# A change to a kernel

A Trainium2 kernel in Tile for eight cores. Each change is traced through the code before it is run; then its result is given, and at the end why.

## The inputs

From the reference program:

~~~python
kernel_name = 'mk_recurrent_d1_jaxref_r4_507147'
~~~

The reference program's inputs, by name, type and shape, before any split over the cores:

~~~text
L0_attn_x: bfloat16 [8, 1024, 256]
L0_attn_input_weights: bfloat16 [256, 256]
L0_attn_xis: bfloat16 [256]
L0_attn_proj_matrix: bfloat16 [256, 256]
L0_ffn_w1_w: bfloat16 [1024, 256]
L0_ffn_w1_s: bfloat16 [1024]
L0_ffn_w2_w: bfloat16 [1024, 256]
L0_ffn_w2_s: bfloat16 [1024]
L0_ffn_h1_w: bfloat16 [1024, 1024]
L0_ffn_h1_s: bfloat16 [1024]
L0_ffn_h2_w: bfloat16 [1024, 1024]
L0_ffn_h2_s: bfloat16 [1024]
L0_ffn_w3_w: bfloat16 [256, 1024]
L0_ffn_w3_s: bfloat16 [256]
~~~

## The kernel

This version passes the check below.

~~~python
import math
import concourse.bass as bass
from concourse import mybir
from concourse.libnrt import logical_to_physical_core_id
from concourse.masks import make_identity
from concourse.replica_groups import get_dma_mask_from_physical
BF = mybir.dt.bfloat16
F32 = mybir.dt.float32
ACT = mybir.ActivationFunctionType
ALU = mybir.AluOpType
ET = mybir.EngineType
CORES = ("core_a", "core_b", "hbm")
CHUNKS = [[0, 1], [2, 3], [4], [5], [6], [7]]
XI = [[0, 1, 2, 3], [4, 6, 5, 7]]
A11, A12, NA22, S1, S2, S3, S4 = range(7)
def input_shard_spec():
    return {
        "L0_attn_x": (CORES, None, None),
        "L0_ffn_h1_w": (("core_a", "core_b"), "hbm"),
        "L0_ffn_h2_w": (("core_a", "core_b"), "hbm"),
        "L0_ffn_h2_s": (("core_a", "core_b"),),
        "L0_ffn_w3_w": (None, CORES),
        "L0_attn_input_weights": (CORES, None),
    }
def kernel(tc, ins, outs):
    nc = tc.nc
    x, out = ins["L0_attn_x"], outs[0]
    w1, w2 = ins["L0_ffn_w1_w"], ins["L0_ffn_w2_w"]
    h1w, h2w, w3 = ins["L0_ffn_h1_w"], ins["L0_ffn_h2_w"], ins["L0_ffn_w3_w"]
    xis = ins["L0_attn_xis"]
    V, G, S, PE = nc.vector, nc.gpsimd, nc.scalar, nc.tensor
    with (
        tc.sbuf_pool(name="const", bufs=1) as cp,
        tc.sbuf_pool(name="work", bufs=2) as wp,
        tc.psum_pool(name="ps", bufs=8) as pp,
    ):
        def ps_f32():
            return pp.tile([128, 512], F32, name="ps", tag="ps")
        def ps_bf():
            return pp.tile([128, 1024], BF, name="psb", tag="ps")
        def flat(ap):
            return ap.rearrange("p a b -> p (a b)")
        ident = cp.tile([128, 128], BF, name="ident")
        x_sb = cp.tile([128, 8, 256], BF, name="x_sb")
        w12_sb = cp.tile([128, 8, 512], BF, name="w12_sb", tag="hB0")
        w12v = w12_sb[:].rearrange("p (a b) n -> p a (b n)", a=4)
        w1_sb, w2_sb = (w12v[:, q, :].rearrange("p (t d) -> p t d", t=4) for q in (0, 1))
        w1T, w2T = (w12v[:, q, :].rearrange("p (k c) -> p k c", k=2) for q in (2, 3))
        wl_sb = cp.tile([128, 2, 128], BF, name="wl_sb")
        pj_sb = cp.tile([128, 512], BF, name="pj_sb")
        iw_sb = cp.tile([32, 256], BF, name="iw_sb")
        h1_sb = cp.tile([128, 1024], BF, name="h1_sb", tag="h1_sb")
        h2_sb = cp.tile([128, 1024], BF, name="h2_sb")
        w3_sb = cp.tile([128, 2, 128], BF, name="w3_sb")
        sca_sb = cp.tile([16, 128], BF, name="sca_sb")
        scb_sb = cp.tile([12, 128], BF, name="scb_sb")
        xis_bc = cp.tile([128, 256], BF, name="xis_bc")
        xv = x[0].rearrange("(p i) d -> p i d", i=8)
        w1v = w1.rearrange("(t p) d -> p t d", p=128)
        w2v = w2.rearrange("(t p) d -> p t d", p=128)
        nc.sync.dma_start(out=x_sb[:, 0:2, :], in_=xv[:, 0:2, :])
        S.dma_start(out=x_sb[:, 2:4, :], in_=xv[:, 2:4, :])
        nc.sync.dma_start(out=w1_sb[:, 0:4, :], in_=w1v[:, 0:4, :])
        S.dma_start(out=w2_sb[:, 0:4, :], in_=w2v[:, 0:4, :])
        S.dma_start(out=x_sb[:, 4:8, :], in_=xv[:, 4:8, :])
        pid = nc.sync.partition_id()
        for q, w in enumerate((w1, w2)):
            nc.sync.dma_start(out=wl_sb[:, q, :], in_=w[bass.ds((pid // 2) * 128 + 512, 128), bass.ds((pid % 2) * 128, 128)])
        nc.sync.dma_start(out=sca_sb[0:8, :], in_=ins["L0_ffn_w1_s"].rearrange("(t p) -> t p", p=128))
        nc.sync.dma_start(out=sca_sb[8:16, :], in_=ins["L0_ffn_w2_s"].rearrange("(t p) -> t p", p=128))
        def load_blocks(dst, src, bs=range(4)):
            sv = src.rearrange("(g c) (k b r) -> b c k g r", c=32, b=4, r=32)
            for b in bs:
                nc.sync.dma_start(
                    out=dst[32 * b : 32 * b + 32, :].rearrange("c (k g r) -> c k g r", r=32, k=sv.shape[2]),
                    in_=sv[b],
                )
        load_blocks(h1_sb, h1w)
        load_blocks(pj_sb, ins["L0_attn_proj_matrix"])
        nc.sync.dma_start(out=iw_sb[:], in_=ins["L0_attn_input_weights"][:, :])
        zero = cp.tile([128, 512], BF, name="zero", tag="zero")
        V.memset(zero[:], 0.0)
        make_identity(nc, ident[:])
        dummy = cp.tile([128, 1], F32, name="dummy")
        eps = cp.tile([128, 1], F32, name="eps")
        V.memset(eps[:], 1e-5)
        nmr = cp.tile([128, 4], F32, name="nmr")
        mhalf = cp.tile([128, 4], F32, name="mhalf")
        V.memset(mhalf[:], -0.5)
        S.activation(dummy[:], zero[:, 0:1], ACT.Sqrt)
        mineW = cp.tile([128, 256], BF, name="mineW")
        evW = cp.tile([128, 8, 256], BF, name="evW", tag="evW")
        pjT = cp.tile([128, 2, 256], BF, name="pjT")
        iwT = cp.tile([128, 2, 32], BF, name="iwT")
        mine = [cp.tile([128, 1792 + 320 * l], BF, name=f"mine{l}") for l in range(2)]
        ev = [cp.tile([128, 8, 1792 + 320 * l], BF, name=f"ev{l}") for l in range(2)]
        recv = [cp.tile([128, 7, 256 * len(c)], BF, name=f"recv{n}") for n, c in enumerate(CHUNKS)]
        sca = cp.tile([128, 16], F32, name="sca")
        scb = cp.tile([128, 12], F32, name="scb")
        bias2 = cp.tile([128, 2], F32, name="bias2")
        xn = cp.tile([128, 8, 512], BF, name="xn", tag="hB1")
        y_sb = [cp.tile([128, 256 * len(c)], BF, name=f"y{n}") for n, c in enumerate(CHUNKS)]
        xnT_all = cp.tile([128, 4, 512], BF, name="xnT", tag="xw")
        xnT = [xnT_all[:, 2 * g : 2 * g + 2, :] for g in range(2)]
        nbc = [cp.tile([128, 512], F32, name=f"nbc{g}", tag=f"nbc{g}") for g in range(2)]
        nhc = cp.tile([128, 2], F32, name="nhc")
        feat = [cp.tile([128, 2, 512], BF, name=f"feat{g}") for g in range(2)]
        s_sb = [cp.tile([128, 4, 256], BF, name=f"s{g}") for g in range(2)]
        hA = [cp.tile([128, 8, 512], BF, name=f"hA{g}", tag=f"hA{g}") for g in range(2)]
        def tr(ps_ap, in_ap):
            n = in_ap.shape[0]
            PE.transpose(ps_ap, in_ap, ident[:n, :n])
        mvs, rss = [], []
        sts = {}
        def ln_bn(t):
            sts[t] = wp.tile([128, 6], F32, name=f"st{t}", bufs=1)
            V.bn_stats(sts[t][:], x_sb[:, t, :])
        def ln_rstd(g, i0=0, i1=4, eng=S):
            if i0 == 0:
                mvs.append(cp.tile([128, 4, 2], F32, name=f"mv{g}"))
                rss.append(cp.tile([128, 4], F32, name=f"rs{g}"))
            for i in range(i0, i1):
                V.bn_aggr(mvs[g][:, i, :], sts[4 * g + i][:])
            if eng is S:
                S.activation(rss[g][:, i0:i1], mvs[g][:, i0:i1, 1], ACT.Sqrt, bias=eps[:])
            else:
                eng.tensor_scalar(rss[g][:, i0:i1], mvs[g][:, i0:i1, 1], 1e-5, None, ALU.add)
                eng.tensor_tensor(rss[g][:, i0:i1], rss[g][:, i0:i1], mhalf[:, i0:i1], ALU.pow)
        def ln_recip(g, i0=0, i1=4):
            V.reciprocal(rss[g][:, i0:i1], rss[g][:, i0:i1])
        def ln_norm(g, i, eng):
            mv, rs = mvs[g], rss[g]
            o, xi = xn[:, 4 * g + i, 0:256], x_sb[:, 4 * g + i, :]
            if eng is S:
                S.activation(o, xi, ACT.Identity, scale=rs[:, i : i + 1], bias=nmr[:, i : i + 1])
            else:
                eng.tensor_scalar(o, xi, mv[:, i, 0:1], rs[:, i : i + 1], ALU.subtract, ALU.mult)
        def xn_transpose(g, eng, i0=0, i1=4):
            n = i1 - i0
            ps = ps_bf()
            for i in range(n):
                for kt in range(2):
                    tr(ps[:, (kt * n + i) * 128 : (kt * n + i + 1) * 128],
                       xn[:, XI[g][i0 + i], kt * 128 : (kt + 1) * 128])
            o = xnT[g][:, :, i0 * 128 : i1 * 128]
            iv = ps[:, 0 : 256 * n].rearrange("p (a b) -> p a b", a=2)
            if eng is S:
                S.copy(o, iv)
            else:
                V.tensor_copy(o, iv)
        def w_transpose(src, dst):
            for h in range(2):
                ps = ps_bf()
                iv = ps[:, 0:512].rearrange("p (a b) -> p a b", a=2)
                for kt in range(2):
                    for i in range(2):
                        tr(iv[:, kt, i * 128 : (i + 1) * 128], src[:, 2 * h + i, kt * 128 : (kt + 1) * 128])
                S.copy(dst[:, :, 256 * h : 256 * h + 256], iv)
        def w_gather():
            ps = ps_bf()
            for q in range(2):
                tr(ps[:, q * 128 : (q + 1) * 128], wl_sb[:, q, :])
            V.tensor_copy(mineW[:], ps[:, 0:256])
            cc.remote_dma_broadcast_einops(evW[:], mineW[:], remote_sem=cc.sems[-1], repeat="R p f -> S p R f")
        raws = {}
        def h_transpose(l, src):
            ps = ps_bf()
            for k in range(4):
                for h in range(2):
                    o = (2 * k + h) * 128
                    tr(ps[:, o : o + 128], src[:, h, k * 128 : (k + 1) * 128])
            raws[l] = cp.tile([128, 1024], BF, name=f"raw{l}", tag="raw")
            V.tensor_copy(raws[l][:], ps[:])
        def h_pieces(l, eng):
            m = mine[l][:, 0:1792].rearrange("p (a b) -> p a b", a=7)
            def blkv(b):
                return m[:, b, :].rearrange("p (k c) -> p k c", k=2)
            rv = raws[l][:].rearrange("p (j c h r) -> p h c j r", j=2, c=2, h=2)
            a11, a12, a21, a22 = rv[:, 0, 0], rv[:, 0, 1], rv[:, 1, 0], rv[:, 1, 1]
            if l:
                eng.tensor_copy(blkv(A11), a11)
                eng.tensor_copy(blkv(A12), a12)
                eng.tensor_scalar(blkv(NA22), a22, -1.0, None, ALU.mult)
            else:
                S.copy(blkv(A11), a11)
                S.copy(blkv(A12), a12)
                S.mul(blkv(NA22), a22, -1.0)
            eng.tensor_tensor(blkv(S1), a21, a22, ALU.add)
            eng.tensor_tensor(blkv(S3), a11, a21, ALU.subtract)
            eng.tensor_tensor(blkv(S2), blkv(S1), a11, ALU.subtract)
            eng.tensor_tensor(blkv(S4), a12, blkv(S2), ALU.subtract)
        def stage1_mm(g, i):
            pab = ps_f32(), ps_f32()
            for q in range(2):
                for kt in range(2):
                    if i < 4:
                        w = (w1T, w2T)[q][:, kt, i * 128 : (i + 1) * 128]
                    else:
                        w = evW[:, 2 * i - 8 + kt, q * 128 : (q + 1) * 128]
                    PE.matmul(pab[q][:], w, xnT[g][:, kt, :], start=kt == 0, stop=kt == 1)
            return pab
        def stage1_half(i, pab, h):
            pab = pab or (ps_f32(), ps_f32())
            o = slice(256 * h, 256 * h + 256)
            for q in range(2):
                for kt in range(2):
                    PE.matmul(pab[q][:, o], (w1T, w2T)[q][:, kt, i * 128 : (i + 1) * 128], xnT[0][:, kt, o],
                              start=h == 0 and kt == 0, stop=kt == 1, skip_group_check=True)
            return pab
        def stage1_post(g, i, pab):
            pa, pb = pab
            sil = wp.tile([128, 512], F32, name="sil", bufs=2)
            S.activation(sil[:], pa[:], ACT.Silu, scale=sca[:, i : i + 1])
            V.scalar_tensor_tensor(hA[g][:, i, :], pb[:], sca[:, 8 + i : 9 + i], sil[:], ALU.mult, ALU.mult)
        def stage1_tile(g, i):
            stage1_post(g, i, stage1_mm(g, i))
        Ts = {}
        def t_tiles(key):
            Ts[key] = [wp.tile([128, 4, 256], BF, name=f"T{n}") for n in range(4)]
        def t_ops(key, src, k0):
            t1, t2, t3, t4 = (t[:, k0 : k0 + 2, :] for t in Ts[key])
            sv = src[:].rearrange("p (k h) n -> p h k n", h=2)[:, :, k0 : k0 + 2, :]
            b11, b12, b21, b22 = sv[:, 0, :, 0:256], sv[:, 0, :, 256:512], sv[:, 1, :, 0:256], sv[:, 1, :, 256:512]
            G.tensor_tensor(t1, b12, b11, ALU.subtract)
            G.tensor_tensor(t2, b22, t1, ALU.subtract)
            G.tensor_tensor(t3, b22, b12, ALU.subtract)
            G.tensor_tensor(t4, t2, b21, ALU.subtract)
        def unit(l, g, src, dst, key, ts, c0, w, fin=False, early=None, keep=None):
            n = len(ts)
            T1, T2, T3, T4 = (t[:, :, c0 : c0 + w] for t in Ts[key])
            sv = src[:].rearrange("p (k h) n -> p h k n", h=2)
            B11, B21 = sv[:, 0, :, c0 : c0 + w], sv[:, 1, :, c0 : c0 + w]
            B22 = sv[:, 1, :, 256 + c0 : 256 + c0 + w]
            P, Q, R, W = ps_f32(), ps_f32(), ps_f32(), ps_f32()
            e = ev[l][:, :, 0:1792].rearrange("p r (b k c) -> p r b k c", b=7, k=2)
            def mm(bank, blk, rhs, first, tis=None):
                for ti, t in enumerate(ts if tis is None else tis):
                    for kt in range(4):
                        PE.matmul(bank[:, ti * w : (ti + 1) * w], e[:, 2 * t + kt // 2, blk, kt % 2, :],
                                  rhs[:, kt, :], start=first and ti == 0 and kt == 0, stop=True,
                                  skip_group_check=True)
            def act(half, c, ap, tis=None):
                if l:
                    a, b = (0, n) if tis is None else (tis[0], tis[-1] + 1)
                    o = dst[:].rearrange("p (k h) n -> p h k n", h=2)[:, half, ts[a] : ts[b - 1] + 1, c + c0 : c + c0 + w]
                    S.activation(o, ap[:, a * w : b * w].rearrange("p (k n) -> p k n", k=b - a), ACT.Gelu)
                    return
                for ti, t in enumerate(ts):
                    if tis is None or ti in tis:
                        j = 2 * t + half
                        S.activation(dst[:, j, c + c0 : c + c0 + w], ap[:, ti * w : (ti + 1) * w], ACT.Gelu,
                                     scale=scb[:, j : j + 1])
            m1 = wp.tile([128, 512], F32, name="m1", bufs=1)
            u2 = wp.tile([128, 512], F32, name="u2")
            u3 = keep or wp.tile([128, 512], F32, name="u3", bufs=1)
            c22 = wp.tile([128, 512], F32, name="c22", bufs=1)
            mm(P, A11, B11, True)
            if fin:
                S.copy(m1[:], P[:])
            else:
                V.tensor_copy(m1[:], P[:])
            mm(Q, S2, T2, True)
            V.tensor_tensor(u2[:], Q[:], m1[:], ALU.add)
            if early:
                early()
            if fin:
                yield
            mm(P, A12, B21, False)
            act(0, 0, P)
            yield
            mm(Q, S3, T3, False)
            V.tensor_tensor(u3[:], Q[:], m1[:], ALU.add)
            yield
            parts = [(0, 2), (2, 3), (3, 4)] if fin else [(0, n)]
            def q22():
                mm(R, S1, T1, True)
                V.tensor_tensor(c22[:], R[:], u3[:], ALU.add)
                act(1, 256, c22)
                if fin:
                    V.tensor_tensor(u2[:], R[:], u2[:], ALU.add)
            def q21():
                mm(W, NA22, T4, True)
                c = wp.tile([128, 512], F32, name="m1", bufs=1) if fin else u3
                V.tensor_tensor(c[:], W[:], u3[:], ALU.add)
                act(1, 0, c)
            (q21 if fin else q22)()
            yield
            if fin:
                q22()
            elif not keep:
                q21()
            yield
            for a, b in parts:
                r = ps_f32() if fin else R
                mm(r, S4, B22, fin, ts[a:b])
                for h in range(1 if fin else 2):
                    k = b - a if fin else (b - a) // 2
                    o = a + h * k
                    V.tensor_tensor(u2[:, o * w : (o + k) * w], r[:, h * k * w : (h + 1) * k * w],
                                    u2[:, o * w : (o + k) * w], ALU.add)
                    act(0, 256, u2, range(o, o + k))
                if fin:
                    yield
        def quarter_left():
            sl = cp.tile([128, 4, 2, 2, 128], BF, name="sl", tag="evW")
            a11, a12, a21, a22 = quarter_blocks()
            V.tensor_tensor(sl[:, 0], a21, a22, ALU.add)
            V.tensor_tensor(sl[:, 1], sl[:, 0], a11, ALU.subtract)
            V.tensor_tensor(sl[:, 2], a11, a21, ALU.subtract)
            V.tensor_tensor(sl[:, 3], a12, sl[:, 1], ALU.subtract)
            return sl
        def quarter_blocks():
            e = ev[0][:, :, NA22 * 256 : NA22 * 256 + 256].rearrange(
                "p (i t j) (k c) -> p i j t k c", i=2, t=2, k=2)
            return e[:, 0, 0], e[:, 0, 1], e[:, 1, 0], e[:, 1, 1]
        def quarter_right(key, eng):
            tl = cp.tile([128, 4, 2, 128], BF, name="tl", tag="h1_sb")
            b11, b12, b21, b22 = quarter_tokens(key)
            eng.tensor_tensor(tl[:, 0], b12, b11, ALU.subtract)
            eng.tensor_tensor(tl[:, 1], b22, tl[:, 0], ALU.subtract)
            eng.tensor_tensor(tl[:, 2], b22, b12, ALU.subtract)
            eng.tensor_tensor(tl[:, 3], tl[:, 1], b21, ALU.subtract)
            return tl
        def quarter_tokens(key):
            t4 = Ts[key][3]
            return [t4[:, 2 * k : 2 * k + 2, 128 * j : 128 * j + 128] for k in range(2) for j in range(2)]
        def quarters(dst, key, sl, tl, us, fill):
            a11, a12, a21, a22 = quarter_blocks()
            b11, b12, b21, b22 = quarter_tokens(key)
            ta = cp.tile([128, 512], F32, name="qa", tag="nbc1")
            tb = wp.tile([128, 512], F32, name="c22", bufs=1)
            m1, u2, u3 = ta[:, 0:256], ta[:, 256:512], tb[:, 0:256]
            def mm(bank, lhs, rhs, first):
                for t in range(2):
                    for k in range(2):
                        PE.matmul(bank[:, t * 128 : (t + 1) * 128], lhs[:, t, k, :], rhs[:, k, :],
                                  start=first and t == 0 and k == 0, stop=True, skip_group_check=True)
            def v(ap):
                return ap.rearrange("p (t n) -> p t n", t=2)
            def uq(i, j):
                return v(us[i][:])[:, :, 128 * j : 128 * j + 128]
            def act(i, j):
                for t in range(2):
                    o = 4 * i + 2 * t + 1
                    S.activation(dst[:, o, 128 * j : 128 * j + 128], uq(i, j)[:, t, :], ACT.Gelu, scale=scb[:, o : o + 1])
            X, Y, Z, W = ps_f32(), ps_f32(), ps_f32(), ps_f32()
            mm(X, a11, b11, True)
            S.copy(m1, X[:, 0:256])
            mm(Y, sl[:, 1], tl[:, 1], True)
            V.tensor_tensor(u2, Y[:, 0:256], m1, ALU.add)
            mm(Z, sl[:, 0], tl[:, 0], True)
            mm(W, a22, tl[:, 3], True)
            fill()
            mm(X, a12, b21, False)
            V.tensor_tensor(uq(0, 0), v(X[:, 0:256]), uq(0, 0), ALU.add)
            act(0, 0)
            mm(Y, sl[:, 2], tl[:, 2], False)
            V.tensor_tensor(u3, Y[:, 0:256], m1, ALU.add)
            V.tensor_tensor(uq(1, 1), v(u3), uq(1, 1), ALU.add)
            V.tensor_tensor(uq(1, 1), v(Z[:, 0:256]), uq(1, 1), ALU.add)
            act(1, 1)
            def rest():
                mm(Z, sl[:, 3], b22, False)
                V.tensor_tensor(uq(1, 0), v(u3), uq(1, 0), ALU.add)
                V.tensor_tensor(uq(1, 0), uq(1, 0), v(W[:, 0:256]), ALU.subtract)
                act(1, 0)
                V.tensor_tensor(uq(0, 1), v(u2), uq(0, 1), ALU.add)
                V.tensor_tensor(uq(0, 1), v(Z[:, 0:256]), uq(0, 1), ALU.add)
                act(0, 1)
            return rest
        def run_keep(*a, early, keep):
            u = unit(*a, early=early, keep=keep)
            for _ in range(4):
                next(u)
            return lambda: next(u, None)
        def run(*a, mid=(), early=None):
            for n, _ in enumerate(unit(*a, early=early)):
                if n < len(mid):
                    mid[n]()
        def norms(g):
            nn = cp.tile([128, 4], F32, name=f"nn{g}")
            nd = tc.dram_tile([4, 128], F32, name=f"nd{g}")
            o, i0, i1 = nn[:], mvs[g][:, :, 1], rss[g][:]
            if g:
                o = o.rearrange("p (a b) -> p a b", a=2)
                i0, i1 = (i.rearrange("p (b a) -> p a b", a=2) for i in (i0, i1))
            G.tensor_tensor(o, i0, i1, ALU.mult)
            G.tensor_tensor(o, o, i1, ALU.mult)
            nc.sync.dma_start(out=nd[:].rearrange("i p -> p i"), in_=nn[:])
            return nd
        def feats(g):
            for r in range(2):
                ps = ps_f32()
                for kt in range(2):
                    PE.matmul(ps[:], pjT[:, kt, r * 128 : (r + 1) * 128], xnT[g][:, kt, :],
                              start=kt == 0, stop=kt == 1)
                V.scalar_tensor_tensor(ps[:], nbc[g][:], nhc[:, r : r + 1], ps[:], ALU.mult, ALU.add)
                S.activation(feat[g][:, r, :], ps[:], ACT.Exp, scale=scb[:, 8 + r : 9 + r])
        def attn(g):
            for t2 in range(2):
                ps = ps_f32()
                for t in range(2):
                    for r in range(2):
                        PE.matmul(ps[:, t * 256 : (t + 1) * 256],
                                  feat[g][:, r, (2 * t2 + t) * 128 : (2 * t2 + t + 1) * 128],
                                  ev[1][:, :, 2048 + 32 * r : 2080 + 32 * r], start=r == 0, stop=r == 1)
                V.tensor_copy(flat(s_sb[g][:, 2 * t2 : 2 * t2 + 2, :]), ps[:])
        EVEN, ODD = (0, 2, 4, 6), (1, 3, 5, 7)
        def last_mm(t, hsrc, ks, ps=None, d0=0, d1=256):
            first = ps is None
            if first:
                ps = ps_f32()
            for n, kt in enumerate(ks):
                PE.matmul(ps[:, d0:d1], hsrc[:, kt, t * 128 : (t + 1) * 128],
                          ev[1][:, kt, 1792 + d0 : 1792 + d1],
                          start=first and n == 0, stop=not first and n == len(ks) - 1, skip_group_check=True)
            return ps
        def last_th(ps, d0=0, d1=256):
            th = wp.tile([128, d1 - d0], F32, name=f"th{d1 - d0}")
            S.activation(th[:], ps[:, d0:d1], ACT.Tanh, scale=0.5)
            return th
        def last_qq(g, t, ps, th, d0=0, d1=256):
            qq = wp.tile([128, d1 - d0], F32, name=f"qq{d1 - d0}")
            V.tensor_tensor(qq[:], ps[:, d0:d1], s_sb[g][:, t, d0:d1], ALU.mult)
            return th, qq, d0, d1
        def last_a(g, t, ps, d0=0, d1=256):
            return last_qq(g, t, ps, last_th(ps, d0, d1), d0, d1)
        def last_b(g, t, tq):
            th, qq, d0, d1 = tq
            sg = wp.tile([128, d1 - d0], BF, name=f"sg{d1 - d0}")
            V.scalar_tensor_tensor(sg[:], th[:], 1.0, qq[:], ALU.add, ALU.mult)
            return sg, d0, d1
        def last_c(g, t, sgd):
            sg, d0, d1 = sgd
            tt = XI[g][t]
            n = next(n for n, c in enumerate(CHUNKS) if tt in c)
            o = CHUNKS[n].index(tt) * 256
            V.tensor_tensor(y_sb[n][:, o + d0 : o + d1], sg[:], x_sb[:, tt, d0:d1], ALU.add)
        def last2_a(g, tiles, hsrc):
            pss = [last_mm(t, hsrc, ODD, last_mm(t, hsrc, EVEN)) for t in tiles]
            return [last_a(g, t, ps) for t, ps in zip(tiles, pss)]
        def last2_b(g, tiles, tqs):
            sgs = [last_b(g, t, tq) for t, tq in zip(tiles, tqs)]
            for t, sg in zip(tiles, sgs):
                last_c(g, t, sg)
        def left_ops(key, src, k0, eng):
            s1, s2, s3, s4 = (t[:, k0 : k0 + 2, :] for t in Ts[key])
            sv = src[:].rearrange("p (k h) (i n) -> p i h k n", h=2, i=2)[:, :, :, k0 : k0 + 2, :]
            a11, a12, a21, a22 = sv[:, 0, 0], sv[:, 0, 1], sv[:, 1, 0], sv[:, 1, 1]
            eng.tensor_tensor(s1, a21, a22, ALU.add)
            eng.tensor_tensor(s2, s1, a11, ALU.subtract)
            G.tensor_tensor(s3, a11, a21, ALU.subtract)
            G.tensor_tensor(s4, a12, s2, ALU.subtract)
        def w3_quarters():
            wv = ev[1][:, :, 1792:2048].rearrange("p (k h) (c n) -> p h c k n", h=2, c=2)
            return wv[:, 0, 0], wv[:, 0, 1], wv[:, 1, 0], wv[:, 1, 1]
        def w3_ops():
            tw = cp.tile([128, 4, 4, 128], BF, name="tw", tag="xw")
            b11, b12, b21, b22 = w3_quarters()
            G.tensor_tensor(tw[:, 0], b12, b11, ALU.subtract)
            G.tensor_tensor(tw[:, 1], b22, tw[:, 0], ALU.subtract)
            G.tensor_tensor(tw[:, 2], b22, b12, ALU.subtract)
            G.tensor_tensor(tw[:, 3], tw[:, 1], b21, ALU.subtract)
            return tw
        def last_unit(key, src, tw):
            S1, S2, S3, S4 = (t[:] for t in Ts[key])
            sv = src[:].rearrange("p (k h) (i n) -> p i h k n", h=2, i=2)
            b11, b12, b21, b22 = w3_quarters()
            def mm(bank, lhs, rhs, first):
                for t in range(2):
                    for kt in range(4):
                        PE.matmul(bank[:, t * 128 : (t + 1) * 128], lhs[:, kt, t * 128 : (t + 1) * 128], rhs[:, kt, :],
                                  start=first and t == 0 and kt == 0, stop=True, skip_group_check=True)
            def post(i, k, c):
                def v(ap):
                    return ap.rearrange("p (t n) -> p t n", t=2)
                th = wp.tile([128, 256], F32, name="th256")
                S.activation(th[:], c, ACT.Tanh, scale=0.5)
                qq = wp.tile([128, 256], F32, name="qq256")
                sg = wp.tile([128, 256], BF, name="sg256")
                tt, dd = slice(2 * i, 2 * i + 2), slice(128 * k, 128 * k + 128)
                V.tensor_tensor(v(qq[:]), v(c), s_sb[0][:, tt, dd], ALU.mult)
                def rest():
                    V.scalar_tensor_tensor(sg[:], th[:], 1.0, qq[:], ALU.add, ALU.mult)
                    V.tensor_tensor(v(y_sb[i][:])[:, :, dd], v(sg[:]), x_sb[:, tt, dd], ALU.add)
                return rest
            P = ps_f32()
            tmp = [wp.tile([128, 512], F32, name="sil", bufs=2) for _ in range(2)]
            m1, u2, u3, c22 = (t[:, o : o + 256] for t in tmp for o in (0, 256))
            mm(P, sv[:, 0, 0], b11, True)
            S.copy(m1, P[:, 0:256])
            yield
            mm(P, sv[:, 0, 1], b21, False)
            rest = post(0, 0, P[:, 0:256])
            Q = ps_f32()
            mm(Q, S2, tw[:, 1], True)
            V.tensor_tensor(u2, Q[:, 0:256], m1, ALU.add)
            yield
            rest()
            mm(Q, S3, tw[:, 2], False)
            V.tensor_tensor(u3, Q[:, 0:256], m1, ALU.add)
            yield
            R = ps_f32()
            mm(R, S1, tw[:, 0], True)
            V.tensor_tensor(c22, R[:, 0:256], u3, ALU.add)
            rest = post(1, 1, c22)
            W = ps_f32()
            mm(W, sv[:, 1, 1], tw[:, 3], True)
            V.tensor_tensor(m1, u3, W[:, 0:256], ALU.subtract)
            rest()
            rest = post(1, 0, m1)
            yield
            mm(R, S4, b22, False)
            V.tensor_tensor(u2, R[:, 0:256], u2, ALU.add)
            rest()
            rest = post(0, 1, u2)
            yield
            rest()
        with tc.collective(
            replica_groups=[list(range(8))],
            shared_outs=[evW[:]] + [e[:] for e in ev] + [r[:] for r in recv],
            sems=3 + len(CHUNKS),
        ) as cc:
            def gather(l):
                cc.remote_dma_broadcast_einops(
                    ev[l][:], mine[l][:], remote_sem=cc.sems[l],
                    repeat="R p f -> S p R f",
                )
            def gather_wait(l):
                cc.wait_inc(cc.sems[l], 16, acquire=[ev[l][:]])
            def send(cs):
                for arm in tc.SwitchCoreId([ET.Pool]):
                    r = arm.logical % 8
                    dst = logical_to_physical_core_id(arm.logical - r, arm.node_id_4)
                    inc = 0
                    for q in range(1, 8):
                        src = logical_to_physical_core_id(arm.logical - r + q, arm.node_id_4)
                        inc += get_dma_mask_from_physical(src, dst).bit_count()
                    for c in cs:
                        if r:
                            cc.remote_dma(
                                recv[c][:, r - 1, :], y_sb[c][:], remote_sem=cc.sems[2 + c],
                                pid=dst % 8, routing_id=arm.pa.rid,
                                dma_engine_mask=get_dma_mask_from_physical(int(arm) % 128, dst),
                            )
                        else:
                            cc.wait_inc(cc.sems[2 + c], inc, acquire=[recv[c][:]])
            def store(cs):
                for own in (True, False):
                    for c in cs:
                        n = len(CHUNKS[c])
                        t0 = CHUNKS[c][0]
                        ov = out.rearrange("r (p i) d -> p r i d", i=8)[:, :, t0 : t0 + n, :]
                        if own:
                            nc.sync.dma_start(out=ov[:, 0], in_=y_sb[c][:].rearrange("p (i d) -> p i d", i=n),
                                              cond=pid == 0)
                        else:
                            nc.sync.dma_start(out=ov[:, 1:8],
                                              in_=recv[c][:].rearrange("p r (i d) -> p r i d", i=n),
                                              cond=pid == 0)
            with tc.manual_schedule(engines={ET.PE, ET.Activation, ET.DVE, ET.Pool}):
                ps = ps_f32()
                for i in range(7):
                    PE.matmul(ps[:], zero[:, 0:128], zero[:], start=True, stop=True)
                G.dma_start(out=scb_sb[0:8, :], in_=ins["L0_ffn_h1_s"].rearrange("(t p) -> t p", p=128))
                G.dma_start(out=scb_sb[8:10, :], in_=xis.rearrange("(t p) -> t p", p=128))
                G.dma_start(out=scb_sb[10:12, :], in_=ins["L0_ffn_w3_s"].rearrange("(t p) -> t p", p=128))
                G.dma_start(out=w3_sb[:], in_=w3.rearrange("(t p) k -> p t k", p=128))
                G.dma_start(out=xis_bc[:], in_=xis.rearrange("(o d) -> o d", o=1).to_broadcast([128, 256]))
                ln_bn(0)
                ln_bn(1)
                ln_rstd(0, 0, 2)
                ln_bn(2)
                ln_bn(3)
                ln_rstd(0, 2, 4)
                ln_recip(0, 0, 2)
                ln_norm(0, 0, V)
                ln_norm(0, 1, V)
                ln_recip(0, 2, 4)
                ln_norm(0, 2, V)
                ln_norm(0, 3, V)
                w_transpose(w1_sb, w1T)
                xn_transpose(0, V, 0, 2)
                w_transpose(w2_sb, w2T)
                w_gather()
                xn_transpose(0, V, 2, 4)
                pst = ps_bf()
                S.activation(dummy[:], zero[:, 0:1], ACT.Silu)
                m0 = stage1_half(0, None, 0)
                m1 = stage1_half(1, None, 0)
                tr(pst[:, :16], sca_sb[:])
                for t in range(4, 8):
                    ln_bn(t)
                    if t == 5:
                        V.tensor_copy(sca[:], pst[:, :16])
                nds = [norms(0)]
                ln_rstd(1, eng=G)
                G.tensor_tensor(nmr[:], mvs[1][:, :, 0], rss[1][:], ALU.mult)
                G.tensor_scalar(nmr[:], nmr[:], -1.0, None, ALU.mult)
                nds.append(norms(1))
                hs_bc = cp.tile([128, 512], BF, name="hs_bc", tag="zero")[:, 0:256]
                load_blocks(h2_sb, h2w, range(3))
                nc.sync.dma_start(out=hs_bc, in_=ins["L0_ffn_h2_s"].rearrange("(o d) -> o d", o=1).to_broadcast([128, 256]))
                for g in range(2):
                    nc.sync.dma_start(
                        out=nbc[g][:], in_=nds[g][:].rearrange("(o i) p -> o (i p)", o=1).to_broadcast([128, 512])
                    )
                load_blocks(h2_sb, h2w, range(3, 4))
                stage1_half(0, m0, 1)
                stage1_half(1, m1, 1)
                m2 = stage1_mm(0, 2)
                stage1_post(0, 0, m0)
                raws[0] = cp.tile([128, 1024], BF, name="raw0", tag="raw")
                V.transpose(raws[0][:], h1_sb[:])
                stage1_post(0, 1, m1)
                stage1_post(0, 2, m2)
                for i in range(2):
                    ln_norm(1, i, V)
                for i in range(2, 4):
                    ln_norm(1, i, S)
                stage1_tile(0, 3)
                h_pieces(0, G)
                gather(0)
                iwsq = cp.tile([128, 2, 32], BF, name="iwsq")
                cc.wait_inc(cc.sems[-1], 16, acquire=[evW[:]])
                stage1_tile(0, 4)
                pst = ps_bf()
                tr(pst[:, :12], scb_sb[:])
                for kt in range(2):
                    tr(pst[:, 64 + kt * 32 : 96 + kt * 32], iw_sb[:, kt * 128 : (kt + 1) * 128])
                V.tensor_copy(scb[:], pst[:, :12])
                V.tensor_copy(flat(iwT[:]), pst[:, 64:128])
                V.tensor_scalar(bias2[:], scb[:, 8:10], 2.0, -math.log(512.0), ALU.mult, ALU.add)
                V.tensor_scalar(nhc[:], scb[:, 8:10], -128.0, None, ALU.mult)
                m5 = stage1_mm(0, 5)
                xn_transpose(1, S)
                stage1_post(0, 5, m5)
                stage1_tile(0, 6)
                stage1_tile(0, 7)
                t_tiles("A0")
                for i in range(8):
                    stage1_tile(1, i)
                    if i == 0:
                        t_ops("A0", hA[0], 0)
                        t_ops("A0", hA[0], 2)
                    if i == 0:
                        V.transpose(flat(pjT[:]), pj_sb[:])
                        V.scalar_tensor_tensor(iwsq[:], iwT[:], -0.5, iwT[:], ALU.mult, ALU.mult)
                        V.tensor_tensor(iwsq[:, 0, :], iwsq[:, 0, :], iwsq[:, 1, :], ALU.add)
                for t in range(2):
                    G.tensor_scalar(w3_sb[:, t, :], w3_sb[:, t, :], scb[:, 10 + t : 11 + t], None, ALU.mult)
                t_tiles("A1")
                t_ops("A1", hA[1], 0)
                t_ops("A1", hA[1], 2)
                gather_wait(0)
                hB = [cp.tile([128, 8, 512], BF, name=f"hB{g}", tag=f"hB{g}") for g in range(2)]
                ps = ps_f32()
                for r in range(2):
                    o = ps[:, r * 32 : (r + 1) * 32]
                    for kt in range(2):
                        PE.matmul(o, pjT[:, kt, r * 128 : (r + 1) * 128], iwT[:, kt, :], start=kt == 0, stop=False)
                    PE.matmul(o, xis_bc[:, r * 128 : (r + 1) * 128], iwsq[:, 0, :], start=False, stop=True)
                for r in range(2):
                    S.activation(mine[1][:, 2048 + 32 * r : 2080 + 32 * r], ps[:, r * 32 : (r + 1) * 32], ACT.Exp,
                                 scale=scb[:, 8 + r : 9 + r], bias=bias2[:, r : r + 1])
                feats(0)
                U0, U1, ALL = (0, 1), (2, 3), (0, 1, 2, 3)
                def early():
                    feats(1)
                    ps = ps_bf()
                    for t in range(2):
                        tr(ps[:, t * 128 : (t + 1) * 128], w3_sb[:, t, :])
                    V.tensor_copy(mine[1][:, 1792:2048], ps[:, 0:256])
                ua = cp.tile([128, 512], F32, name="ua", tag="nbc0")
                c12 = run_keep(0, 0, hA[0], hB[0], "A0", U0, 0, 256, early=early, keep=ua)
                sl = quarter_left()
                tl = quarter_right("A0", V)
                def early(c12=c12):
                    c12()
                    raws[1] = cp.tile([128, 1024], BF, name="raw1", tag="raw")
                    V.transpose(raws[1][:], h2_sb[:])
                    rv = raws[1][:].rearrange("p (k o) -> p k o", k=4)
                    sv = hs_bc.rearrange("p (k o) -> p k o", k=1).to_broadcast([128, 4, 256])
                    V.tensor_tensor(rv, rv, sv, ALU.mult)
                ub = wp.tile([128, 512], F32, name="u3", bufs=1)
                c12 = run_keep(0, 0, hA[0], hB[0], "A0", U1, 0, 256, early=early, keep=ub)
                h_pieces(1, G)
                gather(1)
                rest = quarters(hB[0], "A0", sl, tl, (ua, ub), c12)
                ua = cp.tile([128, 512], F32, name="ua", tag="nbc0")
                c12 = run_keep(0, 1, hA[1], hB[1], "A1", U0, 0, 256, early=rest, keep=ua)
                tl = quarter_right("A1", V)
                t_tiles("B0")
                t_ops("B0", hB[0], 0)
                t_ops("B0", hB[0], 2)
                ub = wp.tile([128, 512], F32, name="u3", bufs=1)
                c12 = run_keep(0, 1, hA[1], hB[1], "A1", U1, 0, 256, early=c12, keep=ub)
                rest = quarters(hB[1], "A1", sl, tl, (ua, ub), c12)
                gather_wait(1)
                hC = [cp.tile([128, 8, 512], BF, name=f"hC{g}", tag=f"hA{g}") for g in range(2)]
                run(1, 0, hB[0], hC[0], "B0", U0, 0, 256, early=rest, mid=[lambda: None, lambda: None, lambda: attn(0)])
                t_tiles("B1")
                t_ops("B1", hB[1], 0)
                t_ops("B1", hB[1], 2)
                tw = w3_ops()
                t_tiles("S0")
                left_ops("S0", hC[0], 0, G)
                run(1, 0, hB[0], hC[0], "B0", U1, 0, 256, mid=[lambda: None, lambda: None, lambda: attn(1)])
                ua = unit(1, 1, hB[1], hC[1], "B1", ALL, 0, 128)
                ub = unit(1, 1, hB[1], hC[1], "B1", ALL, 128, 128, True)
                lu = last_unit("S0", hC[0], tw)
                next(ua)
                left_ops("S0", hC[0], 2, V)
                next(lu)
                next(ua)
                next(lu)
                next(ua)
                next(lu)
                next(ua)
                next(lu)
                next(ua, None)
                next(lu)
                next(ub)
                next(lu, None)
                last2_b(1, (0,), last2_a(1, (0,), hC[1]))
                next(ub)
                (t5,) = last2_a(1, (2,), hC[1])
                next(ub)
                s5 = last_b(1, 2, t5)
                next(ub)
                last_c(1, 2, s5)
                next(ub)
                p1 = last_mm(1, hC[1], EVEN)
                th1 = last_th(last_mm(1, hC[1], ODD, p1))
                next(ub)
                next(ub)
                next(ub)
                q1 = last_qq(1, 1, p1, th1)
                p3 = last_mm(3, hC[1], ODD, None, 0, 128)
                p4 = last_mm(3, hC[1], ODD, None, 128, 256)
                s1 = last_b(1, 1, q1)
                last_c(1, 1, s1)
                q3 = last_a(1, 3, last_mm(3, hC[1], EVEN, p3, 0, 128), 0, 128)
                q4 = last_a(1, 3, last_mm(3, hC[1], EVEN, p4, 128, 256), 128, 256)
                s3 = last_b(1, 3, q3)
                s4 = last_b(1, 3, q4)
                last_c(1, 3, s3)
                last_c(1, 3, s4)
            for cs in ([1], [0], [2, 3], [4, 5]):
                send(cs)
                for c in [cs] if cs[0] > 3 else [[c] for c in cs]:
                    store(c)
~~~

## The check

Each version is built for the chip and then run in the instruction-level simulator with its race detector on. The run must end, and the outputs must be finite and agree with the reference within bounds. A version can fail by a data race, a semaphore race, a deadlock, NaN or inf, wrong values, a read of memory that it has not written, or a refusal by the build. The simulator fills memory that was never written with NaN and refuses most reads of bytes that still belong to an earlier tile. Tile gives a tile its slot at its first write; tiles of one tag take their slots in the order in which the code first writes them, while other ready work may be reordered; a deadlock over slots is found when the kernel is built.

## Change 1, to the kernel above

~~~diff
--- before.py
+++ after.py
@@ -301,13 +301,13 @@
                     act(0, 256, u2, range(o, o + k))
                 if fin:
                     yield
-        def quarter_left():
+        def quarter_left(eng):
             sl = cp.tile([128, 4, 2, 2, 128], BF, name="sl", tag="evW")
             a11, a12, a21, a22 = quarter_blocks()
-            V.tensor_tensor(sl[:, 0], a21, a22, ALU.add)
-            V.tensor_tensor(sl[:, 1], sl[:, 0], a11, ALU.subtract)
-            V.tensor_tensor(sl[:, 2], a11, a21, ALU.subtract)
-            V.tensor_tensor(sl[:, 3], a12, sl[:, 1], ALU.subtract)
+            eng.tensor_tensor(sl[:, 0], a21, a22, ALU.add)
+            eng.tensor_tensor(sl[:, 1], sl[:, 0], a11, ALU.subtract)
+            eng.tensor_tensor(sl[:, 2], a11, a21, ALU.subtract)
+            eng.tensor_tensor(sl[:, 3], a12, sl[:, 1], ALU.subtract)
             return sl
         def quarter_blocks():
             e = ev[0][:, :, NA22 * 256 : NA22 * 256 + 256].rearrange(
@@ -351,15 +351,16 @@
             mm(Z, sl[:, 0], tl[:, 0], True)
             mm(W, a22, tl[:, 3], True)
             fill()
-            mm(X, a12, b21, False)
-            V.tensor_tensor(uq(0, 0), v(X[:, 0:256]), uq(0, 0), ALU.add)
-            act(0, 0)
-            mm(Y, sl[:, 2], tl[:, 2], False)
-            V.tensor_tensor(u3, Y[:, 0:256], m1, ALU.add)
-            V.tensor_tensor(uq(1, 1), v(u3), uq(1, 1), ALU.add)
-            V.tensor_tensor(uq(1, 1), v(Z[:, 0:256]), uq(1, 1), ALU.add)
-            act(1, 1)
-            def rest():
+            def second():
+                mm(X, a12, b21, False)
+                V.tensor_tensor(uq(0, 0), v(X[:, 0:256]), uq(0, 0), ALU.add)
+                act(0, 0)
+                mm(Y, sl[:, 2], tl[:, 2], False)
+                V.tensor_tensor(u3, Y[:, 0:256], m1, ALU.add)
+                V.tensor_tensor(uq(1, 1), v(u3), uq(1, 1), ALU.add)
+                V.tensor_tensor(uq(1, 1), v(Z[:, 0:256]), uq(1, 1), ALU.add)
+                act(1, 1)
+            def third():
                 mm(Z, sl[:, 3], b22, False)
                 V.tensor_tensor(uq(1, 0), v(u3), uq(1, 0), ALU.add)
                 V.tensor_tensor(uq(1, 0), uq(1, 0), v(W[:, 0:256]), ALU.subtract)
@@ -367,11 +368,13 @@
                 V.tensor_tensor(uq(0, 1), v(u2), uq(0, 1), ALU.add)
                 V.tensor_tensor(uq(0, 1), v(Z[:, 0:256]), uq(0, 1), ALU.add)
                 act(0, 1)
-            return rest
-        def run_keep(*a, early, keep):
+            return second, third
+        def run_keep(*a, early, keep, mid=None):
             u = unit(*a, early=early, keep=keep)
-            for _ in range(4):
+            for n in range(4):
                 next(u)
+                if n == 1 and mid:
+                    mid()
             return lambda: next(u, None)
         def run(*a, mid=(), early=None):
             for n, _ in enumerate(unit(*a, early=early)):
@@ -673,7 +676,7 @@
                     V.tensor_copy(mine[1][:, 1792:2048], ps[:, 0:256])
                 ua = cp.tile([128, 512], F32, name="ua", tag="nbc0")
                 c12 = run_keep(0, 0, hA[0], hB[0], "A0", U0, 0, 256, early=early, keep=ua)
-                sl = quarter_left()
+                sl = quarter_left(G)
                 tl = quarter_right("A0", V)
                 def early(c12=c12):
                     c12()
@@ -686,19 +689,19 @@
                 c12 = run_keep(0, 0, hA[0], hB[0], "A0", U1, 0, 256, early=early, keep=ub)
                 h_pieces(1, G)
                 gather(1)
-                rest = quarters(hB[0], "A0", sl, tl, (ua, ub), c12)
+                second, third = quarters(hB[0], "A0", sl, tl, (ua, ub), c12)
                 ua = cp.tile([128, 512], F32, name="ua", tag="nbc0")
-                c12 = run_keep(0, 1, hA[1], hB[1], "A1", U0, 0, 256, early=rest, keep=ua)
+                c12 = run_keep(0, 1, hA[1], hB[1], "A1", U0, 0, 256, early=second, mid=third, keep=ua)
                 tl = quarter_right("A1", V)
                 t_tiles("B0")
                 t_ops("B0", hB[0], 0)
                 t_ops("B0", hB[0], 2)
                 ub = wp.tile([128, 512], F32, name="u3", bufs=1)
                 c12 = run_keep(0, 1, hA[1], hB[1], "A1", U1, 0, 256, early=c12, keep=ub)
-                rest = quarters(hB[1], "A1", sl, tl, (ua, ub), c12)
+                second, third = quarters(hB[1], "A1", sl, tl, (ua, ub), c12)
                 gather_wait(1)
                 hC = [cp.tile([128, 8, 512], BF, name=f"hC{g}", tag=f"hA{g}") for g in range(2)]
-                run(1, 0, hB[0], hC[0], "B0", U0, 0, 256, early=rest, mid=[lambda: None, lambda: None, lambda: attn(0)])
+                run(1, 0, hB[0], hC[0], "B0", U0, 0, 256, early=second, mid=[lambda: None, third, lambda: attn(0)])
                 t_tiles("B1")
                 t_ops("B1", hB[1], 0)
                 t_ops("B1", hB[1], 2)
~~~

### Trace

1. The hunks, in order.
- `quarter_left(eng)`: four SBUF bf16 operations on `sl` (tag "evW", `bufs=1`) move from V to a chosen engine.
- `quarters`: the block from `mm(X, a12, b21, False)` to `act(1, 1)` becomes the closure `second`; the former `rest` becomes `third`. PSUM X, Y, Z, W are touched, and also `us`, `qa` (tag "nbc1") and `tb` (tag "c22").
- `run_keep` gains `mid`, called after the second `next(u)`.
- `quarter_left(G)` is the call.
- The first `quarters` call: `second` goes in as `early` and `third` as `mid` of the unit with `keep=ua` (tag "nbc0").
- The second `quarters` call: `second` is `early`, and `third` is `mid[1]` of `run(1, 0, ..., U0)`.

2. Is `quarter_left(G)` legal? The operands are `sl` and `quarter_blocks()`, a view of `ev[0]`, all in SBUF. The Trainium skill bars GpSimd from PSUM. Each operation is elementwise on all 128 partitions, so each Q7 core reads the partitions it wrote itself, and Tile supplies the dependency waits in any case. The first write of `sl` takes the evW slot. Its last readers are the `stage1_mm` matmuls of group 1, issued on PE ahead of the units. `gather_wait(0)` comes before the units and `quarter_left(G)`. Outside `quarter_left`, the readers of `sl` are matmuls in `quarters`, which follow in the code. On Pool, the earlier `t_ops("A1", ...)` are done from data already available, and `h_pieces(1, G)` follows. This closes.

3. The yields of `unit` with `fin=False` need counting. First `next`: `mm(P, A11...)`, m1, `mm(Q, S2...)`, u2, `early()`, `mm(P, A12...)`, `act(0, 0, P)`, then a yield. Second `next`: `mm(Q, S3, T3, False)`, then `V.tensor_tensor(u3[:], Q[:], m1[:], ALU.add)`, then a yield. Third `next`: `q22()`, yield. Fourth: no `q21` when `keep` is set, yield. In `run_keep`, `if n == 1 and mid: mid()` therefore runs after the write of `u3`. In `run`, `mid[1]` also runs after the second yield, at the same place.

4. PSUM slots, pool of 8. Can the longer lives of X, Y, Z, W overfill it? At the first `quarters`, X, Y, Z, W are written, and `fill()` finishes the older unit's R. That unit's P and Q are finished too, and its W was never written because `keep` skips `q21`. The next unit writes P and Q while X, Y, Z, W are open: 4 + 2 = 6, plus possibly the old R, giving 7. `second` ends X and Y. `third` ends Z and W before `q22` writes R. This stays within 8. Accumulation also holds, because each tile has its own bank and X, Y and Z keep their bits between the `first` matmul and the later one. This closes.

5. The temporaries in `third`. `u2` lies in `ta`, tag "nbc1". The next first write under that tag is the next `quarters`, long after. `u3` there is `tb`, tag "c22", `bufs=1`. The next c22 first write is in `q22`, which is the third `next`, after `third`. Program order on V is then `third`'s reads first and the new c22 afterwards. This closes.

6. The remaining operands of `third` are `uq(i, j)`, views of `us[i]`. In the first call `us = (ua, ub)` with `ua = cp.tile([128, 512], F32, name="ua", tag="nbc0")` in pool `cp`, `bufs=1`. The tuple holds the old tile. After the call a new `ua` with the same tag is made and passed as `keep=ua`. The question is which comes first on V: the first write of the new `ua`, or the last use of the old one.

The unit has `u3 = keep or ...`, so `u3` is the new `ua`. By step 3 its first write is in the second `next`, before `mid()`. `third` then issues `V.tensor_tensor(uq(0, 1), v(u2), uq(0, 1), ALU.add)`, a second add into it, and `act(0, 1)`, which reads it on ScalarE. All of these touch the old `ua`.

The tag has one slot. The new tile's first write must wait for the old tile's release, and that release depends on every access to the old tile, including those in `third`. Those accesses sit behind the waiting write on the same engine.

7. Could the scheduler move `third` ahead of the write? The region is `tc.manual_schedule(engines={ET.PE, ET.Activation, ET.DVE, ET.Pool})`, which names DVE, so V's order appears to be the written one. By the Trainium skill VectorE's queue is strict FIFO, so a V instruction that waits also holds the ones behind it. The u3 add waits for the slot, and the `uq(0, 1)` adds that would free it stand behind. Before the change `rest` was `early`, called in the first `next` and so ahead of the u3 write, and there was no cycle. Reordering does not clearly rescue the new version: with DVE held to code order, the cycle is closed on every run.

8. The same test at the second call. `ub = wp.tile([128, 512], F32, name="u3", bufs=1)` is `us[1]` for the second `quarters`. The following `run(1, 0, ...)` passes no `keep`, so the unit takes `wp.tile(..., name="u3", bufs=1)`, the same default tag and single slot. Its first write is again in the second `next`, while `third` sits in `mid[1]` after it and uses `uq(1, 0)`, a view of the old `ub`. This is a second cycle of the same kind. `second` is safe in both calls, since it runs as `early`. The old `ub` in the first call meets no such clash: its successor is first written in the following U1 unit, after `third`.

9. Could the old tile instead be overwritten silently, giving wrong values or a stale read? Tile makes a release that depends on all accessors of a tile, and the new tile gets its slot only at its first write. So the overlap shows as waiting rather than as overwriting. The deadlock over slots is found when the kernel is built.

10. Weighing. The Pool move, the PSUM count and the c22 and nbc1 temporaries hold. The certain fault, met first, is tag "nbc0": the new `ua` is written as `u3` before `third` has finished with the old `ua`. Tag "u3" repeats it later. The forecast is a deadlock over a slot, reported at build.

Verdict before the run: it deadlocks (chance of passing: 4 in 100).

### Result

The version deadlocked.

~~~text
concourse.bass_interp.DeadlockException: Deadlock detected!
Tile ua_737 (needed by I-797, InstTensorTensor from kernel.py::272) is waiting for a slot of tag 'nbc0' of pool 'const' (bufs=1); all of that tag's slots are held by ua_542.
If the tiles on a line above must be live at the same time, raise bufs= for their tag or give some of them another tag.
Core 0, ins I-802, InstTensorTensor from kernel.py::365 deadlocked waiting for instruction I-797, InstTensorTensor from kernel.py::272 to start in instruction I-802
Core 0, ins I-803, InstTensorTensor from kernel.py::366 deadlocked waiting for instruction I-802, InstTensorTensor from kernel.py::365 to complete in instruction I-803
Core 0, ins I-804, InstActivation from kernel.py::345 deadlocked waiting for instruction I-803, InstTensorTensor from kernel.py::366 to complete in instruction I-804
Core 0, ins I-805, InstActivation from kernel.py::345 deadlocked waiting for instruction I-803, InstTensorTensor from kernel.py::366 to complete in instruction I-805
Core 0, ins I-805, InstActivation from kernel.py::345 deadlocked waiting for instruction I-804, InstActivation from kernel.py::345 to start in instruction I-805
Core 0, ins I-806, InstTensorTensor from kernel.py::368 deadlocked waiting for instruction I-803, InstTensorTensor from kernel.py::366 to start in instruction I-806
Core 0, ins I-807, InstTensorTensor from kernel.py::369 deadlocked waiting for instruction I-806, InstTensorTensor from kernel.py::368 to complete in instruction I-807
Core 0, ins I-808, InstActivation from kernel.py::345 deadlocked waiting for instruction I-807, InstTensorTensor from kernel.py::369 to complete in instruction I-808
Core 0, ins I-808, InstActivation from kernel.py::345 deadlocked waiting for instruction I-805, InstActivation from kernel.py::345 to start in instruction I-808
Core 0, ins I-809, InstActivation from kernel.py::345 deadlocked
~~~

## Trying a fix

Step 6 found it: I-797, the `u3` add at line 272, needs `ua_737` while `ua_542` holds 'nbc0'. I-802 and I-803 queue behind it; I-806 and I-807 (lines 368, 369) and I-808 still use `ua_542`. Step 8's 'u3' tag repeats it. The print is cut at I-809.

~~~diff
--- before.py
+++ after.py
@@ -374,5 +374,5 @@
             for n in range(4):
                 next(u)
-                if n == 1 and mid:
+                if n == 0 and mid:
                     mid()
             return lambda: next(u, None)
@@ -702,5 +702,5 @@
                 gather_wait(1)
                 hC = [cp.tile([128, 8, 512], BF, name=f"hC{g}", tag=f"hA{g}") for g in range(2)]
-                run(1, 0, hB[0], hC[0], "B0", U0, 0, 256, early=second, mid=[lambda: None, third, lambda: attn(0)])
+                run(1, 0, hB[0], hC[0], "B0", U0, 0, 256, early=second, mid=[third, lambda: None, lambda: attn(0)])
                 t_tiles("B1")
                 t_ops("B1", hB[1], 0)
~~~

Both `third` calls now follow the first yield, after `act(0, 0, P)` and before the new `u3` is written, so the old `ua` and `ub` can be released. `second` stays separate as `early`, and `quarter_left(G)` stays. PSUM holds X, Y, Z, W, P and Q, six of 8. The `c22` and T tiles are also finished before their successors. The remaining risk is an unseen dependence behind the first deadlock, which appears small. Chance of passing: 93 in 100.

The patched version passed the check.

The run confirms that both placements of `third` together pass the check; the patched version was not run on a chip. No run tested either hunk alone, so the "u3" cycle follows from the code and was not shown by a run. The patch removes the fault itself, since no access of `third` is left behind the `u3` write. It gives up part of the change: `mm(Q, S3, T3, False)` no longer stands between `second` and `third`. Other tags for the second `ua` and for the later `u3` are another place to mend.

## Why change 1 failed

Two rules decide it. By the check's slot rule a new tile needs its slot at its first write; Tile releases the older tile only after all its accessors. Where the tag has one slot, an accessor of the older tile placed behind that write on an engine held to code order closes a cycle. Before the change `rest` ran as `early`, ahead of the `u3` write, which protected the same tiles.

On a chip. The build stops while the instructions are being ordered, so no program exists and nothing reaches a chip.

The trace in hindsight. Step 6 decides the case, and step 8 holds by the code. Step 6 is wrong in placing all the later accesses to the old `ua` on the engine of the waiting write: `act(0, 1)` runs on ScalarE, and the message shows I-808 waiting for the add I-807. The cycle stands through the adds on V. Step 6 is also incomplete where it calls the `uq(i, j)` views the remaining operands: `third` also reads `sl[:, 3]` and `b22`, a view of `Ts[key][3]`, and neither adds a cycle. Step 7 took `manual_schedule` by its name to fix DVE to code order; the message bears this out. The first V instruction shown behind the waiting write is, by the hunk's line numbers, the first `uq(1, 0)` add of `third`, which touches `ub` and stands in front of the `uq(0, 1)` adds. The cycle on tag "u3" that step 8 named was not seen in a message, as the build stopped at "nbc0". In the patched version `third` precedes the `u3` write at both calls, so neither order is left.

To carry over. When a block is moved later past a yield in a fixed engine order, list every tile it still touches. Where all slots of a tag are held, check that no first write waiting for one of them stands in an engine's fixed order ahead of an access that must finish, directly or through a dependence, before the slot is free.
